# Edge pass: splitting the adjacency block stores into smaller DMAs and re-placing them around the attribute loads on the sync queue

A Trainium2 kernel in raw Bass, reviewed for correctness before it was run.

## The reference

~~~python
import numpy as np
import jax
import jax.numpy as jnp
def _softmax(x, axis=-1):
    return jax.nn.softmax(x, axis=axis)
def _gelu(x):
    return jax.nn.gelu(x, approximate=True)
def _silu(x):
    return jax.nn.silu(x)
def _sigmoid(x):
    return jax.nn.sigmoid(x)
def _layernorm(x, axis=-1, eps=1e-05):
    m = jnp.mean(x, axis=axis, keepdims=True)
    v = jnp.var(x, axis=axis, keepdims=True)
    return (x - m) / jnp.sqrt(v + eps)
def _scatter_add(tgt, idx, src, axis=0):
    return tgt.at[idx].add(src)
def _segment_sum(src, seg, n):
    return jax.ops.segment_sum(src, seg, n)
kernel_name = 'mk_gnn_preln_d2_gnn_r8_d6ea26'
def setup_inputs(seed: int=0):
    np.random.seed(seed)
    _w = jnp.asarray
    def _rec_inputs():
        import jax
        import jax.numpy as jnp
        _gk = jax.random.key(seed)
        x = -0.0001006 + 1 * jax.random.normal(jax.random.fold_in(_gk, 1), (12500, 96), jnp.float32)
        src = jax.random.randint(jax.random.fold_in(_gk, 2), (400000,), 0, 12500, jnp.int32)
        dst = jax.random.randint(jax.random.fold_in(_gk, 3), (400000,), 0, 12500, jnp.int32)
        _o = jnp.argsort(dst, stable=True)
        src = src[_o]
        dst = dst[_o]
        edge_attr_32 = 0.000196303 + 1.00016 * jax.random.normal(jax.random.fold_in(_gk, 11), (400000, 32), jnp.float32)
        edge_weight = jax.random.uniform(jax.random.fold_in(_gk, 13), (400000,), jnp.float32, 0.0, 0.999998)
        return (x, src, dst, edge_attr_32, edge_weight)
    x, src, dst, edge_attr_32, edge_weight = _rec_inputs()
    def _L0_gnn_setup():
        import jax, jax.numpy as jnp
        import numpy as np
        N, E = (6250, 100000)
        ND, ED = (96, 32)
        def _gelu(x):
            return jax.nn.gelu(x, approximate=False)
        key = jax.random.key(seed)
        ks = jax.random.split(key, 16)
        s = lambda fan_in: 1.0 / np.sqrt(fan_in)
        inp = {'x': jax.random.normal(ks[0], (N, ND), jnp.float32), 'edge_index': jax.random.randint(ks[1], (2, E), 0, N, jnp.int32), 'edge_attr': jax.random.normal(ks[2], (E, ED), jnp.float32), 'mW1': jax.random.uniform(ks[3], (ND + ED, ND), jnp.float32, -s(ND + ED), s(ND + ED)), 'mb1': jnp.zeros((ND,), jnp.float32), 'mW2': jax.random.uniform(ks[4], (ND, ND), jnp.float32, -s(ND), s(ND)), 'mb2': jnp.zeros((ND,), jnp.float32), 'gW1': jax.random.uniform(ks[5], (ND + ED, ND), jnp.float32, -s(ND + ED), s(ND + ED)), 'gb1': jnp.zeros((ND,), jnp.float32), 'gW2': jax.random.uniform(ks[6], (ND, 1), jnp.float32, -s(ND), s(ND)), 'gb2': jnp.zeros((1,), jnp.float32), 'uW1': jax.random.uniform(ks[7], (2 * ND, ND), jnp.float32, -s(2 * ND), s(2 * ND)), 'ub1': jnp.zeros((ND,), jnp.float32), 'uW2': jax.random.uniform(ks[8], (ND, ND), jnp.float32, -s(ND), s(ND)), 'ub2': jnp.zeros((ND,), jnp.float32), 'ln_g': jnp.ones((ND,), jnp.float32), 'ln_b': jnp.zeros((ND,), jnp.float32)}
        return inp
    _L0_gnn_all = _L0_gnn_setup()
    _L0_gnn_in = {k: v for k, v in _L0_gnn_all.items() if k in ('mW1', 'mb1', 'mW2', 'mb2', 'gW1', 'gb1', 'gW2', 'gb2', 'uW1', 'ub1', 'uW2', 'ub2', 'ln_g', 'ln_b')}
    del _L0_gnn_all
    def _L1_gnn_setup():
        import jax, jax.numpy as jnp
        import numpy as np
        N = 6250
        E = 100000
        D = 96
        N_LAYER = 2
        def _gcn_conv(x, edge_index, edge_weight, W, b):
            n = x.shape[0]
            h = x @ W
            loop = jnp.arange(n, dtype=edge_index.dtype)
            row = jnp.concatenate([edge_index[0], loop])
            col = jnp.concatenate([edge_index[1], loop])
            w = jnp.concatenate([edge_weight, jnp.ones((n,), h.dtype)])
            deg = jax.ops.segment_sum(w, col, num_segments=n)
            deg_safe = jnp.where(deg > 0, deg, 1.0)
            dinv = jnp.where(deg > 0, jax.lax.rsqrt(deg_safe), 0.0)
            norm = dinv[row] * w * dinv[col]
            msg = norm[:, None] * h[row]
            out = jax.ops.segment_sum(msg, col, num_segments=n)
            return out + b
        key = jax.random.key(seed)
        ks = jax.random.split(key, 12)
        s = 1.0 / np.sqrt(D)
        x = jax.random.normal(ks[0], (N, D), jnp.float32)
        edge_index = jax.random.randint(ks[1], (2, E), 0, N, dtype=jnp.int64)
        edge_weight = jax.random.uniform(ks[2], (E,), jnp.float32)
        return {'x': x, 'edge_index': edge_index, 'edge_weight': edge_weight, 'W0': jax.random.normal(ks[3], (D, D), jnp.float32) * s, 'b0': jnp.zeros((D,), jnp.float32), 'W1': jax.random.normal(ks[4], (D, D), jnp.float32) * s, 'b1': jnp.zeros((D,), jnp.float32), 'Wr0': jax.random.normal(ks[5], (D, D), jnp.float32) * s, 'br0': jax.random.normal(ks[6], (D,), jnp.float32) * 0.01, 'Wr1': jax.random.normal(ks[7], (D, D), jnp.float32) * s, 'br1': jax.random.normal(ks[8], (D,), jnp.float32) * 0.01}
    _L1_gnn_all = _L1_gnn_setup()
    _L1_gnn_in = {k: v for k, v in _L1_gnn_all.items() if k in ('W0', 'b0', 'W1', 'b1', 'Wr0', 'br0', 'Wr1', 'br1')}
    del _L1_gnn_all
    return {'x': x, 'src': src, 'dst': dst, 'edge_attr_32': edge_attr_32, 'edge_weight': edge_weight, 'L0_gnn_mW1': _L0_gnn_in['mW1'], 'L0_gnn_mb1': _L0_gnn_in['mb1'], 'L0_gnn_mW2': _L0_gnn_in['mW2'], 'L0_gnn_mb2': _L0_gnn_in['mb2'], 'L0_gnn_gW1': _L0_gnn_in['gW1'], 'L0_gnn_gb1': _L0_gnn_in['gb1'], 'L0_gnn_gW2': _L0_gnn_in['gW2'], 'L0_gnn_gb2': _L0_gnn_in['gb2'], 'L0_gnn_uW1': _L0_gnn_in['uW1'], 'L0_gnn_ub1': _L0_gnn_in['ub1'], 'L0_gnn_uW2': _L0_gnn_in['uW2'], 'L0_gnn_ub2': _L0_gnn_in['ub2'], 'L0_gnn_ln_g': _L0_gnn_in['ln_g'], 'L0_gnn_ln_b': _L0_gnn_in['ln_b'], 'L1_gnn_W0': _L1_gnn_in['W0'], 'L1_gnn_b0': _L1_gnn_in['b0'], 'L1_gnn_W1': _L1_gnn_in['W1'], 'L1_gnn_b1': _L1_gnn_in['b1'], 'L1_gnn_Wr0': _L1_gnn_in['Wr0'], 'L1_gnn_br0': _L1_gnn_in['br0'], 'L1_gnn_Wr1': _L1_gnn_in['Wr1'], 'L1_gnn_br1': _L1_gnn_in['br1']}
def reference(x, src, dst, edge_attr_32, edge_weight, L0_gnn_mW1, L0_gnn_mb1, L0_gnn_mW2, L0_gnn_mb2, L0_gnn_gW1, L0_gnn_gb1, L0_gnn_gW2, L0_gnn_gb2, L0_gnn_uW1, L0_gnn_ub1, L0_gnn_uW2, L0_gnn_ub2, L0_gnn_ln_g, L0_gnn_ln_b, L1_gnn_W0, L1_gnn_b0, L1_gnn_W1, L1_gnn_b1, L1_gnn_Wr0, L1_gnn_br0, L1_gnn_Wr1, L1_gnn_br1):
    import jax
    import jax.numpy as jnp
    def _L0_gnn_ref(x, edge_index, edge_attr, mW1, mb1, mW2, mb2, gW1, gb1, gW2, gb2, uW1, ub1, uW2, ub2, ln_g, ln_b):
        import jax, jax.numpy as jnp
        import numpy as np
        N, E = (6250, 100000)
        ND, ED = (96, 32)
        def _gelu(x):
            return jax.nn.gelu(x, approximate=False)
        src, dst = (edge_index[0], edge_index[1])
        edge_input = jnp.concatenate([x[src], edge_attr], axis=-1)
        messages = _gelu(edge_input @ mW1 + mb1) @ mW2 + mb2
        gates = jax.nn.sigmoid(_gelu(edge_input @ gW1 + gb1) @ gW2 + gb2)
        aggregated = jax.ops.segment_sum(messages * gates, dst, num_segments=x.shape[0])
        combined = jnp.concatenate([x, aggregated], axis=-1)
        update = _gelu(combined @ uW1 + ub1) @ uW2 + ub2
        h = x + update
        mu = jnp.mean(h, axis=-1, keepdims=True)
        var = jnp.mean(jnp.square(h - mu), axis=-1, keepdims=True)
        return (h - mu) * jax.lax.rsqrt(var + 1e-05) * ln_g + ln_b
    def _L1_gnn_ref(x, edge_index, edge_weight, W0, b0, W1, b1, Wr0, br0, Wr1, br1):
        import jax, jax.numpy as jnp
        import numpy as np
        N = 6250
        E = 100000
        D = 96
        N_LAYER = 2
        def _gcn_conv(x, edge_index, edge_weight, W, b):
            n = x.shape[0]
            h = x @ W
            loop = jnp.arange(n, dtype=edge_index.dtype)
            row = jnp.concatenate([edge_index[0], loop])
            col = jnp.concatenate([edge_index[1], loop])
            w = jnp.concatenate([edge_weight, jnp.ones((n,), h.dtype)])
            deg = jax.ops.segment_sum(w, col, num_segments=n)
            deg_safe = jnp.where(deg > 0, deg, 1.0)
            dinv = jnp.where(deg > 0, jax.lax.rsqrt(deg_safe), 0.0)
            norm = dinv[row] * w * dinv[col]
            msg = norm[:, None] * h[row]
            out = jax.ops.segment_sum(msg, col, num_segments=n)
            return out + b
        layers = ((W0, b0, Wr0, br0), (W1, b1, Wr1, br1))
        for W, b, Wr, br in layers:
            h_in = x
            xc = _gcn_conv(x, edge_index, edge_weight, W, b)
            g = jax.nn.sigmoid(h_in @ Wr + br)
            x = jax.nn.relu((1.0 - g) * h_in + g * xc)
        return x
    edge_index = jnp.stack([src, dst])
    h = jnp.maximum(_layernorm(x, axis=-1), 0.0)
    x = x + _L0_gnn_ref(h, edge_index, edge_attr_32, L0_gnn_mW1, L0_gnn_mb1, L0_gnn_mW2, L0_gnn_mb2, L0_gnn_gW1, L0_gnn_gb1, L0_gnn_gW2, L0_gnn_gb2, L0_gnn_uW1, L0_gnn_ub1, L0_gnn_uW2, L0_gnn_ub2, L0_gnn_ln_g, L0_gnn_ln_b)
    h = jnp.maximum(_layernorm(x, axis=-1), 0.0)
    x = x + _L1_gnn_ref(h, edge_index, edge_weight, L1_gnn_W0, L1_gnn_b0, L1_gnn_W1, L1_gnn_b1, L1_gnn_Wr0, L1_gnn_br0, L1_gnn_Wr1, L1_gnn_br1)
    return x
_drawn_inputs = setup_inputs
def setup_inputs(seed=0):
    import zlib
    import numpy as np
    out = dict(_drawn_inputs(seed))
    spreads = {'L0_gnn_mb1': (0.0, 0.1),
     'L0_gnn_mb2': (0.0, 0.1),
     'L0_gnn_gb1': (0.0, 0.8),
     'L0_gnn_ub1': (0.0, 0.276),
     'L0_gnn_ub2': (0.0, 0.1),
     'L0_gnn_ln_g': (1.0, 0.2),
     'L0_gnn_ln_b': (0.0, 0.1),
     'L1_gnn_b0': (0.0, 0.722),
     'L1_gnn_b1': (0.0, 0.398)}
    factors = {'edge_weight': 30.599,
     'L0_gnn_gW1': 4.739,
     'L0_gnn_gW2': 8.0,
     'L1_gnn_br0': 64.0,
     'L1_gnn_br1': 64.0}
    for name, (base, spread) in spreads.items():
        noise = np.random.default_rng([zlib.crc32(name.encode()), seed]).standard_normal(out[name].shape)
        drawn = base * np.exp(spread * noise) if base else spread * noise
        out[name] = jnp.asarray(drawn.astype(out[name].dtype))
    for name, factor in factors.items():
        out[name] = (out[name] * factor).astype(out[name].dtype)
    return out
~~~

## The kernel before

This version passed the check below.

Parts that the change does not touch are left out, as marked.

~~~python
import contextlib
import concourse.bass as bass
import concourse.mybir as mybir
from concourse.alu_op_type import AluOpType as ALU
F32 = mybir.dt.float32
I32 = mybir.dt.int32
BF16 = mybir.dt.bfloat16
F16 = mybir.dt.float16
ACT = mybir.ActivationFunctionType
AX = mybir.AxisListType
N = 12500
E = 400000
D = 96
ED = 32
P = 128
EPS = 1e-5
TILES_PER_CHUNK = 7
CHUNK = P * TILES_PER_CHUNK
CHUNKS = -(-N // CHUNK)
NODES = CHUNKS * CHUNK
CF = TILES_PER_CHUNK * D
QUAD = 4
GROUP = 8
QUADS_PER_ITER = 4
GROUPS_PER_ITER = 2
TILES_PER_ITER = QUAD * QUADS_PER_ITER
ITERS = -(-E // (P * TILES_PER_ITER))
QUADS = ITERS * QUADS_PER_ITER
GROUPS = ITERS * GROUPS_PER_ITER
TILES = ITERS * TILES_PER_ITER
EDGES = TILES * P
WINDOW = 64
WINDOW_LOG2 = 6
ACC = NODES + WINDOW
GATE_ROW = D
DEG_ROW = D + 1
ACC_ROWS = D + 2
H2 = 2 * D
GB = GROUPS // 4
WEIGHT_LOADS = 17 + QUAD
SETUP_STEPS = 21
POOL_CONSTANTS = 12
COUNT_COPIES = 10
MIX_STEPS = 6
PAD_TILES = (EDGES - E) // P
PAD_GROUPS = -(-(EDGES - E) // (P * GROUP))
QUAD_SPARED = [min(QUAD - 1, max(0, PAD_TILES - QUAD * s)) for s in range(QUADS_PER_ITER)]
GROUP_SPARED = [min(GROUP - 1, max(0, PAD_TILES - GROUP * b)) for b in range(GROUPS_PER_ITER)]
HALF = CHUNK // 2
HALVES = 2 * CHUNKS
BLOCKS = CHUNKS * TILES_PER_CHUNK
FAN = 7
OCTET = 8
WIDTH = 20
UNIT_QUADS = 24
UNIT_OCTETS = UNIT_QUADS // 2
SIDE = QUAD * UNIT_QUADS
UNITS = 16
SIDE_TILES = SIDE * UNITS
SIDE_QUADS = SIDE_TILES // QUAD
OCTETS = SIDE_TILES // OCTET
MAIN_TILES = TILES - SIDE_TILES
STEP_SIZE = (2, 4)
PAIR_GROUPS = sum(STEP_SIZE)
STEP_TILES = max(STEP_SIZE) * GROUP
UNIT_STEPS = 4
UNIT_GROUPS = UNIT_STEPS // 2 * PAIR_GROUPS
MAIN_GROUPS = MAIN_TILES // GROUP
LEAD_GROUPS = MAIN_GROUPS - UNITS * UNIT_GROUPS
LEAD_STEPS = 3
STEPS = LEAD_STEPS + UNIT_STEPS * UNITS
UNIT_SLOTS = [(k, slot) for k in range(LEAD_STEPS, LEAD_STEPS + UNIT_STEPS) for slot in range(STEP_SIZE[k % 2])]
STEPS_OF = [(STEPS + 1) // 2, STEPS // 2]
FANS = UNIT_QUADS * WIDTH
OCTET_FANS = 2 * WIDTH
LAST_PLACE = WIDTH - FAN
BANK_BLOCKS = (24, 25, 24, 25)
BANK_FIRST = (0, 24, 49, 73)
HALF_BLOCKS = BLOCKS // 2
HALF_Z = HALF_BLOCKS * FAN
Z_PAD = HALF_Z + 1
BANK_Z = tuple(b * FAN + (b >= HALF_BLOCKS) for b in BANK_FIRST)
WIDE_Z = BLOCKS * WIDTH
PIECES = 14
PIECE_BLOCKS = BLOCKS // PIECES
PIECE_Z = PIECE_BLOCKS * OCTET_FANS
HALF_PIECES = PIECES // 2
RING = 4
RING_TURNS = 2 * PIECES // RING
MIX_UNITS = HALVES // 2
MIX_AFTER = (2, 6)
MIX_STEPS_AT = (1, 3)
TANH_AFTER = (6, 12)
SEGMENT_AFTER = tuple(-(-(m + 1) * PIECES // UNIT_GROUPS) - 1 for m in range(UNIT_GROUPS))
ADD_PARTS = 6
ADD_PART = UNIT_QUADS // ADD_PARTS
LATE_GROUPS = SIDE_TILES // GROUP
MASKED = MAIN_TILES - SIDE_TILES
PASSES = 2 * (N // WINDOW + 1)
NEVER = 1.0e6
ROUNDER = 12582912.0
CONV_SPARED = [min(GROUP - 1, max(0, PAD_TILES - GROUP * b)) for b in range(LEAD_GROUPS)]
SEG_CREDIT, ACC_CREDIT, SIDE_CREDIT = PAIR_GROUPS, PAIR_GROUPS, 1
BANKS = 3
PARTS = 2 * len(BANK_BLOCKS)
QUAD_PARTS = len(BANK_BLOCKS)
BUILT_CREDIT, EVAC_CREDIT, EATEN_CREDIT, OUT_CREDIT = 2 * QUAD_PARTS, BANKS - 1, RING, 2
BUILD_FROM = ITERS - OCTETS
OCTET_PAIRS = OCTETS // 2
SLICES = BUILD_FROM
SLICE = SIDE_TILES // SLICES
ALL_PREP = 35
UPD_ROWS = D + 3
def after(engine, semaphore, value):
    if not (isinstance(value, int) and value <= 0):
        engine.wait_ge(semaphore, value)
class Steps:
# ... lines 118 to 124 left out
LN_CENTRE = 3
LN_STATS = 6
FIRST_READ = 4
FIRST_STEPS = FIRST_READ + 3
SRC_COPIES = 6
DEG_STEPS = 4
SECOND_X1 = 3
SECOND_CENTRED = SECOND_X1 + LN_CENTRE
SECOND_STEPS = SECOND_CENTRED + 2
COMB_READ = 1
COMB_STEPS = 2
def build(nc, io):
    ctx = contextlib.ExitStack()
    with ctx:
        def sb(name, shape, dt=F32):
            return ctx.enter_context(nc.sbuf_tensor(name, shape, dt))
        def ps(name, columns):
            return ctx.enter_context(nc.psum_tensor(name, [P, columns], F32))
        def sem(name):
            return ctx.enter_context(nc.semaphore(name))
        def dram(name, shape):
            return nc.dram_tensor(name, shape, F32).ap()
        def sb_in(phase, name, shape, dt=F32):
            return phase.enter_context(nc.sbuf_tensor(name, shape, dt))
# ... lines 149 to 155 left out
        feat_src = dram("feat_src", [D, NODES])
        adjacency = [dram(f"adjacency{i}", [HALF_PIECES, P, OCTETS, PIECE_Z]) for i in range(2)]
        feat_keep = [dram(f"feat_keep{l}", [D, NODES]) for l in range(2)]
        rel_keep = dram("rel_keep", [P, 2 * MAIN_TILES])
# ... lines 160 to 397 left out
        mx = {k: sem(f"mix_{k}") for k in ("in", "gate", "tanh", "steps", "done", "out")}
        cb = [{k: sem(f"comb{l}_{k}") for k in ("in0", "in1", "steps", "kept")} for l in range(2)]
        s_x1_in = [sem(f"x1_in{p}") for p in range(2)]
        s_out_t = sem("out_transposed")
# ... lines 402 to 430 left out
        TABLE_SLOTS = [(pb[:, 0:2 * H2], 0, 2), (pb[:, 512:512 + 2 * H2], 2, 2),
                       (sg[0][:, 0:2 * H2], 4, 2), (sg[1][:, 0:H2], 6, 1)]
        out_ps = [sg, table_ps]
        NODE_SLOTS = [(0, 4), (4, 3)]
        def rows_ps(l, p):
            return sg if l == 1 and p == 1 else table_ps
        def node_slot(banks, k, f=D):
            return banks[k // 4][:, f * (k % 4):f * (k % 4 + 1)]
# ... lines 439 to 447 left out
        def is_at(c, *chunks):
            return isinstance(c, int) and c in chunks
        def load_feat(queue, c, p):
            queue.dma_start(feat_in[p], whole_chunk(feat_src, c)).then_inc(s_feat_in[p], 16)
# ... lines 452 to 457 left out
        def wait_apart(eng, semaphore, value):
            eng.wait_ge(semaphore, value)
            if not isinstance(value, int):
                eng.sem_inc(s_passed, 1)
        def load_rounds(eng):
            return eng.value_load(rounds_i[0:1, 0:1], min_val=1, max_val=N // WINDOW + 1)
        def gathered(it, unit, spared):
            return it * (16 * unit) + 16 * (unit - spared)
        def gathers_back(pool, semaphores, counts, s_round):
            pool.inc_swdge_sem(semaphores, counts, mode="sub").then_inc(s_round, 1)
        def edge_pass(eng, rounds, iteration, round_end=None, part=None, round_start=None, alone=0, end=None, turns=False):
            with eng.Fori(0, rounds) as r:
                n0 = eng.snap(r * ITERS)
                o0 = eng.snap(r * OCTETS)
                w0 = eng.snap(r * OCTET_PAIRS)
                def turn(half, h):
                    return ((h, eng.snap(r * (ITERS // 2) + half)),) if turns else ()
# ... lines 475 to 481 left out
                def pair(w, final):
                    for h in range(2):
                        o = eng.snap(w * 2 + h) if not isinstance(w, int) else w * 2 + h
                        last = final and h == 1
                        it = o + BUILD_FROM
                        iteration(it, n0 + it, False, last, (o, eng.snap(o0 + o), h, eng.snap(w0 + w)),
                                  None if last else (o + 1, eng.snap(o0 + o + 1)), *turn(w + BUILD_FROM // 2, h))
                if round_start:
                    round_start(r)
                prepare(0, None)
                for c in range(1, SLICES - 1):
                    prepare(c, None)
                prepare(SLICES - 1, (0, o0))
                for w in range(alone):
                    pair(w, False)
                with eng.Fori(alone, OCTET_PAIRS - 1) as w:
                    pair(w, False)
                pair(OCTET_PAIRS - 1, True)
                if round_end:
                    round_end(r)
# ... lines 502 to 522 left out
        def _(sp):
# ... lines 524 to 527 left out
                            ("upd_bottom", upd_bottom), ("upd_b1", upd_b1), ("upd_w2", upd_w2),
                            ("conv_w0", conv_w[0]), ("conv_w1", conv_w[1]), ("conv_b0", conv_b[0]),
                            ("conv_b1", conv_b[1]), ("mix_b0", mix_b[0]), ("mix_b1", mix_b[1])):
                sp.dma_start(t[:, :], io[name]).then_inc(s_weights, 16)
            for name, t in (("gate_w2", gate_w2), ("gate_b2", gate_b2), ("ln_g", ln_g), ("ln_b", ln_b)):
                sp.dma_start(t[:, :], io[name].partition_broadcast(P)).then_inc(s_weights, 16)
            sp.dma_start(weight[:, :], io["weight"]).then_inc(s_weights, 16)
            sp.wait_ge(s_pool_const, 1)
            for t in range(QUAD):
                sp.dma_start(w_attr[ED * t:ED * (t + 1), H2 * t:H2 * (t + 1)], io["w_attr"]).then_inc(s_weights, 16)
            sp.wait_ge(s_ready, 1)
            rounds = load_rounds(sp)
            def table(c, p):
                sp.wait_ge(s_src_ht, 4 * c + 4)
                sp.dma_start(whole_chunk(feat_src, c), feat_c[p][:, :]).then_inc(s_feat_src[p], 16)
                sp.wait_ge(s_src_ev, SRC_COPIES * c + SRC_COPIES)
                sp.dma_start(chunk(src_table, c), s_c[p][:, :]).then_inc(s_table_out[p], 16)
                sp.dma_start(chunk(h_src, c), hc_c[p]).then_inc(s_h_out[p], 16)
            def source(c, p, pair):
                if not is_at(c, CHUNKS - 2, CHUNKS - 1):
                    sp.wait_ge(s_src, LN_STATS * c + LN_CENTRE)
                    sp.dma_start(x_c[p][:, :], chunk(io["x"], c + 2)).then_inc(s_x_in[p], 16)
                if not is_at(c, 0, 1):
                    table(c - 2, p)
            over_chunks(sp, source)
            table(CHUNKS - 2, CHUNKS % 2)
            table(CHUNKS - 1, (CHUNKS - 1) % 2)
            def store_blocks(o, nb, h, i):
                if i == 0:
                    wait_apart(sp, s_evac, nb * PARTS + (PARTS + EVAC_CREDIT))
                kept = blocks[h][:, :, :].rearrange("p (i c b) z -> p i c (b z)", i=2, c=HALF_PIECES)
                sp.dma_start(adjacency[i][:, :, bass.ds(o, 1), :].rearrange("c p q z -> p c (q z)"),
                             kept[:, i, :, :]).then_inc(s_block_out[h], 16)
            def edges(it, n, first, last, build, ahead, turn):
                h = turn[0]
                if not (isinstance(it, int) and it < 2):
                    for s in range(QUADS_PER_ITER):
                        wait_apart(sp, s_gath[s], gathered(it - 2, QUAD, QUAD_SPARED[s]))
                sp.dma_start(src_ids[h][:, :].rearrange("p (g t) -> p g t", t=GROUP),
                             io["src"][bass.ds(it * GROUPS_PER_ITER, GROUPS_PER_ITER), :, :].rearrange("g p t -> p g t")
                             ).then_inc(s_ids[h], 16)
                for b in range(GROUPS_PER_ITER):
                    if not first:
                        sp.wait_ge(s_attr_mm, QUADS_PER_ITER * (n - 1) + 2 * b + 2)
                    sp.dma_start(attr[b][:, :], chunk(io["attr"], it * 2 + b)).then_inc(s_attr[b], 16)
                    if build:
                        o, nb, h, _ = build
                        if not (isinstance(o, int) and o < 2):
                            store_blocks(o - 2, nb - 2, h, b)
            def load_side_edges(c, done):
                cols = bass.ds(MAIN_TILES + c * SLICE, SLICE)
                sp.dma_start(prep_i[0][:, :], io["src_side"][:, bass.ds(c * SLICE, SLICE)]).then_inc(s_prep_in, 16)
                sp.dma_start(prep_i[1][:, :], io["dst"][:, cols]).then_inc(s_prep_in, 16)
                sp.dma_start(prep_i[2][:, :], io["dst"][0:1, cols].partition_broadcast(P)).then_inc(s_prep_in, 16)
            def keep_side_rel(c, done):
                wait_apart(sp, s_prep, done * ALL_PREP + ALL_PREP)
                sp.dma_start(rel_keep[:, bass.ds(MAIN_TILES + MASKED + c * SLICE, SLICE)],
                             prep_rel[:, :]).then_inc(s_prep_out, 16)
            def edges_start(r):
                wait_apart(sp, s_round[0], r + 1)
            def edges_end(r):
                o0 = sp.snap(r * OCTETS)
                for h in range(2):
                    for i in range(2):
                        store_blocks(OCTETS - 2 + h, o0 + (OCTETS - 2 + h), h, i)
                for h in range(2):
                    wait_apart(sp, s_block_out[h], r * (32 * OCTET_PAIRS) + (32 * OCTET_PAIRS + 32))
            sp.wait_ge(s_never, 1)
            sp.sem_inc(s_prep_out, 16)
            sp.sem_inc(s_built, BUILT_CREDIT)
            sp.sem_inc(s_evac, EVAC_CREDIT)
            for h in range(2):
                sp.sem_inc(s_block_out[h], 32)
            edge_pass(sp, rounds, edges, edges_end, round_start=edges_start, alone=1,
                      part=load_side_edges, end=keep_side_rel, turns=True)
            def store_table(c, l):
                sp.wait_ge(tb[l]["scaled"], 2 * c + 2)
                sp.dma_start(chunk(conv_table[l], c), table_chunk(c)).then_inc(tb[l]["out"], 16)
            def store_feat(c, p):
                sp.wait_ge(s_up_ht, 4 * c + 4)
                sp.dma_start(whole_chunk(feat_keep[0], c), feat_c[p][:, :]).then_inc(s_feat_new[p], 16)
            def update(c, p, pair):
                further = not is_at(c, CHUNKS - 2, CHUNKS - 1)
                if further:
                    sp.wait_ge(s_up_u, c + 1)
                    load_feat(sp, c + 2, p)
                    sp.wait_ge(s_first, FIRST_STEPS * c + FIRST_READ)
                    load_hidden(sp, c + 2, p)
                if not is_at(c, 0, 1):
                    store_feat(c - 2, p)
                    store_table(c - 2, 0)
                sp.wait_ge(s_second, SECOND_STEPS * c + SECOND_X1)
                sp.dma_start(chunk(x1_keep, c), x_c[p][:, :]).then_inc(s_x1_out, 16)
                if further:
                    sp.wait_ge(s_second, SECOND_STEPS * c + SECOND_CENTRED)
                    sp.wait_ge(s_x1_out, 16 * c + 16)
                    load_nodes(sp, c + 2, p)
            for p in range(2):
                sp.wait_ge(s_h_out[p], 16 * (CHUNKS // 2))
            over_chunks(sp, update)
# ... lines 628 to 634 left out
            for l in range(2):
# ... lines 636 to 659 left out
                def conv_unit(u, n0, u0, h0, late, mix, more, s=cv[l], m=mx):
# ... lines 661 to 664 left out
                    for k in range(UNIT_STEPS):
                        if more or k < UNIT_STEPS - 2:
                            step = k + LEAD_STEPS
                            load_step_after(step % 2, u * 2 + step // 2, step, n0, late, u)
                        if mix and k == 1:
                            wait_apart(sp, m["done"], h0 + u * 2 + 2)
                            store_mix_half(u * 2)
# ... lines 672 to 674 left out
                    if mix:
                        wait_apart(sp, m["done"], h0 + u * 2 + 3)
                        store_mix_half(u * 2 + 1)
                sp.sem_inc(cv[l]["seg"], SEG_CREDIT)
                sp.sem_inc(cv[l]["acc"], ACC_CREDIT)
                sp.sem_inc(cv[l]["added"], SIDE_CREDIT)
                sp.sem_inc(cv[l]["eaten"], EATEN_CREDIT)
                sp.sem_inc(cv[l]["out"], OUT_CREDIT)
                if l == 0:
                    sp.sem_inc(mx["done"], 1)
                    sp.sem_inc(mx["out"], 32)
                with sp.Fori(0, passes) as p:
                    wait_apart(sp, s_round[l + 1], p + 1)
# ... lines 688 to 709 left out
                def store_kept(c, p):
                    sp.wait_ge(cb[0]["kept"], c + 1)
                    sp.dma_start(whole_chunk(feat_keep[1], c), h_t[p][0:D, :]).then_inc(s_kept_out[p], 16)
                def store_out(c):
# ... lines 714 to 740 left out
        def _(pool):
# ... lines 742 to 775 left out
            for p in range(2):
                pool.wait_ge(s_table_out[p], 16 * (CHUNKS // 2))
            def gather(it, n, first, last, build, ahead, turn):
                h, loaded = turn
                wait_apart(pool, s_ids[h], 16 * loaded + 16)
# ... lines 781 to 813 left out
            for l in range(2):
                pool.wait_ge(tb[l]["out"], 16 * CHUNKS)
                if l == 1:
                    pool.wait_ge(cb[0]["kept"], CHUNKS)
                def gather_group(n, j, slot, spared, s=cv[l], l=l):
                    wait_apart(pool, s["seg"], n + (SEG_CREDIT - PAIR_GROUPS + 1))
                    for t in range(spared, GROUP):
# ... lines 821 to 824 left out
                        ).then_inc(s_rows[j][slot], 16)
                def gather_step(k, j, m, n0, c0, u=0):
                    wait_apart(pool, s_conv_ids[j], c0 * (16 * STEPS_OF[j]) + m * 16 + 16)
                    for slot in range(STEP_SIZE[j]):
                        g = group_of(k, slot, u)
                        gather_group(n0 + g, j, slot, CONV_SPARED[g] if isinstance(g, int) else 0)
                def conv_unit(u, n0, c0):
                    for k in range(LEAD_STEPS, LEAD_STEPS + UNIT_STEPS):
                        gather_step(k, k % 2, u * 2 + k // 2, n0, c0, u)
# ... lines 834 to 850 left out
        def _(pe):
# ... lines 852 to 887 left out
            def attr_product(n, s, free):
# ... lines 889 to 892 left out
                for h in range(2):
                    last = nc.tensor.matmul(
                        attr_ps[s % 2][:, 512 * h:512 * h + 2 * H2], attr[s // 2][:, P * (s % 2):P * (s % 2 + 1)],
                        w_attr[:, 2 * H2 * h:2 * H2 * (h + 1)], start=True, stop=True)
                last.then_inc(s_attr_mm, 1)
            def bank_free(i):
                if i >= BANKS:
                    return i - BANKS + 1
                return max(j for j in range(PARTS) if j % BANKS == i) + 1 - PARTS
            def load_places(nb):
                wait_apart(pe, s_pick, nb + 1)
                _, places = nc.values_load_multi_w_load_instructions(
                    side_off[0:1, :], engines=[mybir.EngineType.PE], min_val=0, max_val=LAST_PLACE,
                    skip_runtime_bounds_check_because="DVE has bounded them")
                return [(0, *places[0:QUAD - 1]), (0, *places[QUAD - 1:])]
            def build_part(i, nb, places):
                q, b = divmod(i, QUAD_PARTS)
                if b == 0:
                    pe.wait_ge(s_yz, nb * OCTET + QUAD * (q + 1))
                pe.wait_ge(s_evac, nb * PARTS + (EVAC_CREDIT + bank_free(i)))
                m, first, z0 = BANK_BLOCKS[b], BANK_FIRST[b], BANK_Z[b]
                flat = part_bank[i % BANKS][:, 0:WIDTH * m]
# ... lines 915 to 925 left out
                op.then_inc(s_built, 1)
            def edges(it, n, first, last, build, ahead):
                if build:
                    nb = build[1]
# ... lines 930 to 933 left out
                for s in range(QUADS_PER_ITER):
# ... lines 935 to 948 left out
                    if build:
                        build_part(2 * s + 1, nb, places)
            def edges_end(r):
                pe.wait_ge(s_acc, r * GROUPS + GROUPS)
                pe.wait_ge(s_evac, r * (PARTS * OCTETS) + (PARTS * OCTETS + EVAC_CREDIT))
            edge_pass(pe, rounds, edges, edges_end)
            def hidden(c, p, pair):
                pe.wait_ge(s_feat_in[p], 16 * pair + 16)
# ... lines 957 to 994 left out
            for l in range(2):
                pe.wait_ge(tb[l]["scaled"], 2 * CHUNKS)
                def segment(k, j, m, slot, n0, u=0, s=cv[l]):
                    if slot == 0 and k >= 2:
                        pe.wait_ge(s["acc"], n0 + group_of(k - 1, ACC_CREDIT, u))
                    pe.wait_ge(s_rows[j][slot], rows_gathered(m, j, slot))
# ... lines 1001 to 1022 left out
                def conv_unit(u, w, n0, u0, h0, loaded, mix, s=cv[l]):
                    pe.wait_ge(s["out"], u0 + u + (OUT_CREDIT - 1))
                    for i in range(PIECES):
                        piece(w, i, loaded)
                        if i in SEGMENT_AFTER:
                            m = SEGMENT_AFTER.index(i)
                            unit_segment(m, u, n0)
                            if mix and m in MIX_AFTER:
                                mix_products(h0 + (u * 2 + MIX_AFTER.index(m)))
                def conv_pair(v, n0, u0, h0, r0, mix):
# ... lines 1033 to 1035 left out
                with pe.Fori(0, passes) as p:
                    n0, u0 = pe.snap(p * MAIN_GROUPS), pe.snap(p * UNITS)
                    c0 = conv_pass(p, l, passes)
                    h0, r0 = pe.snap(c0 * HALVES), pe.snap(c0 * (UNITS // 2))
                    wait_apart(pe, s_round[l + 1], p + 1)
                    for k in range(LEAD_STEPS):
# ... lines 1042 to 1047 left out
                def combine(c, p, pair, l=l):
                    if l == 0:
                        pe.wait_ge(cb[0]["kept"], c + 1)
                        table_rows(c, p, 1)
                    else:
# ... lines 1053 to 1059 left out
        def _(act):
# ... lines 1061 to 1068 left out
            act.wait_ge(s_bias, 5)
            def copy_transposed(c, p, pair, semaphore, kept):
                for k0, k1 in ((0, 4), (4, TILES_PER_CHUNK)):
                    nc.scalar.activation(h_t[p][0:D, P * k0:P * k1], pa[0:D, P * k0:P * k1], ACT.Copy).then_inc(semaphore, 1)
                after(act, kept[p], 16 * pair)
                for k0, k1 in ((0, 4), (4, TILES_PER_CHUNK)):
                    nc.scalar.activation(by_tile(feat_c[p][:, :])[:, k0:k1, :],
# ... lines 1076 to 1088 left out
                copy_transposed(c, p, pair, s_src_ht, s_feat_src)
                if not is_at(c, 0):
                    evacuate(c - 1, 1 - p, pair - (1 - p))
            act.wait_ge(s_setup, SETUP_STEPS)
            over_chunks(act, source)
            evacuate(CHUNKS - 1, (CHUNKS - 1) % 2, CHUNKS // 2 - 1)
            act.wait_ge(s_ready, 1)
            rounds = load_rounds(act)
            def gelu(n, s):
                act.wait_ge(s_added, QUADS_PER_ITER * n + s + 1)
                flat = hid[s][:, :, :].rearrange("p t f -> p (t f)")
                nc.scalar.activation(flat, flat, ACT.Gelu).then_inc(s_gelu, 1)
            def tanh(n, s, free):
                act.wait_ge(s_dotted, QUADS_PER_ITER * n + s + 1)
                if free:
                    act.wait_ge(s_gated, QUADS_PER_ITER * n + s - 1)
                nc.scalar.activation(gate_t[s % 2][:, :], logit[s % 2][:, :], ACT.Tanh,
                                     bias=gate_b2_half[:, 0:1], scale=0.5).then_inc(s_tanh, 1)
            def weigh(n, s):
                act.wait_ge(s_gcol, QUADS_PER_ITER * n + s + 1)
                m = msg[s % 2]
                for t in range(QUAD):
                    op = nc.scalar.activation(m[:, t, 0:D], hid[s][:, t, 0:D], ACT.Copy, scale=m[:, t, GATE_ROW:GATE_ROW + 1])
                op.then_inc(s_gated, 1)
            def keep_part(i, nb, h, w):
                q, b = divmod(i, QUAD_PARTS)
                if i == 0:
                    act.wait_ge(s_block_out[h], w * 32 + 32)
                act.wait_ge(s_built, nb * PARTS + (i + 1 + BUILT_CREDIT))
                m, first = BANK_BLOCKS[b], BANK_FIRST[b]
                nc.scalar.activation(
                    blocks[h][:, first:first + m, WIDTH * q:WIDTH * (q + 1)],
                    part_bank[i % BANKS][:, 0:WIDTH * m].rearrange("p (b w) -> p b w", w=WIDTH),
                    ACT.Copy).then_inc(s_evac, 1)
            def edges(it, n, first, last, build, ahead):
                if first:
                    gelu(n, 0)
                    gelu(n, 1)
                    tanh(n, 0, False)
                for s in range(QUADS_PER_ITER):
                    weigh(n, s)
                    if build:
                        keep_part(2 * s, *build[1:])
                    if s + 1 < QUADS_PER_ITER:
                        tanh(n, s + 1, not (first and s == 0))
                    elif not last:
                        tanh(n + 1, 0, True)
                    if s + 2 < QUADS_PER_ITER:
                        gelu(n, s + 2)
                    elif not last:
                        gelu(n + 1, s + 2 - QUADS_PER_ITER)
                    if build:
                        keep_part(2 * s + 1, *build[1:])
            act.wait_ge(s_added, 1)
            for p in range(2):
# ... lines 1144 to 1153 left out
            act.wait_ge(s_rel_out, 32)
            edge_pass(act, rounds, edges, lambda r: act.wait_ge(s_acc, r * GROUPS + GROUPS),
                      end=prepared)
            def hidden(c):
# ... lines 1158 to 1161 left out
                                         ACT.Gelu, bias=upd_b1[:, 0:1]).then_inc(s_up_g, 1)
                nc.scalar.activation(u_t[GATE_ROW:ACC_ROWS, :], acc[GATE_ROW:ACC_ROWS, bass.ds(c * CHUNK, CHUNK)],
                                     ACT.Copy).then_inc(s_up_g, 1)
            def new_h(c, p, pair):
                act.wait_ge(s_up_t, c + 1)
                after(act, tb[0]["mm"], c - 1)
                copy_transposed(c, p, pair, s_up_ht, s_feat_new)
            def update(c, p, pair):
                if not is_at(c, CHUNKS - 1):
                    hidden(c + 1)
                if not is_at(c, 0):
                    new_h(c - 1, 1 - p, pair - (1 - p))
                act.wait_ge(s_second, SECOND_STEPS * c + SECOND_CENTRED)
                nc.scalar.activation(m_c[:, :], q_c[p], ACT.Square).then_inc(s_second_sq, 1)
            for p in range(2):
                act.wait_ge(s_feat_src[p], 16 * (CHUNKS // 2))
                load_feat(act, p, p)
                load_nodes(act, p, p)
            act.wait_ge(s_ones, 1)
            hidden(0)
            over_chunks(act, update)
            new_h(CHUNKS - 1, (CHUNKS - 1) % 2, CHUNKS // 2 - 1)
            passes = load_passes(act)
            for l in range(2):
                act.wait_ge(tb[l]["scaled"], 2 * CHUNKS)
                if l == 0:
                    for h in range(2):
                        act.wait_ge(s_block_out[h], rounds * (32 * OCTET_PAIRS) + 32)
                        act.wait_ge(s_feat_new[h], 16 * (CHUNKS // 2))
                else:
                    for p in range(2):
                        act.wait_ge(s_kept_out[p], 16 * (CHUNKS // 2))
                def load_piece(w, i, u, nu, s=cv[l]):
                    slot = (PIECES * w + i) % RING
                    act.wait_ge(s["eaten"], nu * PIECES + (i - RING + 1 + EATEN_CREDIT))
                    act.dma_start(ring[slot][:, :, :],
                                  adjacency[i // HALF_PIECES][i % HALF_PIECES, :, bass.ds(u * UNIT_OCTETS, UNIT_OCTETS), :]
                                  ).then_inc(s_ring[slot], 16)
                def mix_tanh(h, m=mx, l=l):
                    act.wait_ge(m["gate"], h + 1)
                    nc.scalar.activation(mix_c, gate_ps, ACT.Tanh, bias=mix_b_half[l][:, 0:1],
                                         scale=0.5).then_inc(m["tanh"], 1)
                def conv_unit(u, w, u0, h0, mix, more, s=cv[l]):
                    nu = act.snap(u0 + u)
                    for i in range(RING, PIECES):
                        load_piece(w, i, u, nu)
                        if mix and i in TANH_AFTER:
                            mix_tanh(h0 + (u * 2 + TANH_AFTER.index(i)))
                    if more:
                        for i in range(RING):
                            load_piece(w + 1, i, u + 1, nu + 1)
                    act.wait_ge(s["eaten"], nu * PIECES + (PIECES + EATEN_CREDIT))
                    act.wait_ge(s["added"], nu + SIDE_CREDIT)
                    nc.scalar.activation(side_out, side_ps[w], ACT.Copy,
                                         scale=side_flag[0:D, 0:1]).then_inc(s["out"], 1)
# ... lines 1217 to 1231 left out
                if l == 0:
                    def keep(c, p, pair):
                        act.wait_ge(cb[0]["steps"], COMB_STEPS * c + COMB_STEPS)
                        after(act, tb[1]["mm"], c - 1)
                        after(act, s_kept_out[p], 16 * pair)
                        nc.scalar.activation(h_t[p][0:D, :], pre_c[p], ACT.Relu).then_inc(cb[0]["kept"], 1)
                    over_chunks(act, keep)
        @block.vector
        def _(dve):
# ... lines 1241 to 1312 left out
            assert do.n == SETUP_STEPS
            dve.sem_inc(s_ready, 1)
            over_chunks(dve, source, begin=1)
            new_source(CHUNKS - 1, (CHUNKS - 1) % 2)
# ... lines 1317 to 1343 left out
            dve.wait_ge(s_ready, 1)
            rounds = load_rounds(dve)
            v.tensor_tensor(by_group, by_group, first_base[:, :].unsqueeze(2).to_broadcast([P, GROUPS, GROUP]),
                            ALU.subtract).then_inc(s_window, 1)
# ... lines 1348 to 1358 left out
            def add(it, n, s):
                i = QUADS_PER_ITER * n + s
                dve.wait_ge(s_gath[s], gathered(it, QUAD, QUAD_SPARED[s]))
                dve.wait_ge(s_attr_mm, i + 1)
                pair = hid[s][:, :, :].rearrange("p (b t) f -> p b (t f)", b=2)
                v.tensor_tensor(pair, attr_ps[s % 2][:, :].rearrange("p (b c) -> p b c", b=2)[:, :, 0:2 * H2], pair,
# ... lines 1365 to 1374 left out
            def gate(it, n, s, free):
# ... lines 1376 to 1383 left out
                v.tensor_scalar(m[:, :, GATE_ROW], gate_t[s % 2][:, :], 0.5, 0.5, ALU.mult, ALU.add).then_inc(s_gcol, 1)
            def pick_sides(o, nb):
                cols = bass.ds(o * OCTET, OCTET)
                dve.wait_ge(s_built, nb * PARTS + (BUILT_CREDIT - PARTS + 1))
                v.tensor_copy(side_now[:, 0:4, :], side_res[:, 0:4, cols])
                v.tensor_copy(side_now[:, 4, :], side_z[:, cols])
                v.tensor_copy(side_off[0:1, :].rearrange("p (q t) -> p q t", q=2),
                              side_res[0:1, 4, cols].rearrange("p (q t) -> p q t", q=2)[:, :, 1:QUAD]).then_inc(s_pick, 1)
            def spread_sides(q, t0, nb):
                if q == 0 and t0 == 0:
                    dve.wait_ge(s_pick, nb + 1)
                if t0 == 0:
                    dve.wait_ge(s_built, nb * PARTS + (QUAD_PARTS * (q - 1) + BUILT_CREDIT))
                for t in (t0, t0 + 1):
                    place = side_now[:, 4, QUAD * q + t:QUAD * q + t + 1]
# ... lines 1399 to 1406 left out
            def window_sum(it, n, g, first):
                add_window(it, n, g, ACC_ROWS, first, s_seg, QUADS_PER_ITER * n + 2 * g + 2, s_acc)
            def edges(it, n, first, last, build, ahead):
                if first:
                    add(it, n, 0)
# ... lines 1412 to 1532 left out
            dve.wait_ge(s_rel_out, 32)
            dve.wait_ge(s_prep_out, rounds * (16 * SLICES) + 16)
            def dinv_of(c, k=0, m=TILES_PER_CHUNK):
                return dinv[:, bass.ds(c * TILES_PER_CHUNK + k, m)]
# ... lines 1537 to 1607 left out
            for l in range(2):
# ... lines 1609 to 1612 left out
                def spread_group(n, j, slot, s=cv[l]):
# ... lines 1614 to 1619 left out
                    v.tensor_tensor(conv_s[j][slot], conv_s[j][slot],
                                    conv_wt[j][:, cols].unsqueeze(2).to_broadcast([P, GROUP, WINDOW]),
                                    ALU.mult).then_inc(s["weighted"], 1)
                def spread_step(k, j, m, slot, n0, c0, u=0):
                    if slot == 0:
                        dve.wait_ge(s_conv_edges[j], c0 * (32 * STEPS_OF[j]) + m * 32 + 32)
                    spread_group(n0 + group_of(k, slot, u), j, slot)
                def add_group(k, j, slot, n0, late, chained, u=0, s=cv[l]):
# ... lines 1628 to 1651 left out
                def mix(h, hn, s=mx, l=l):
# ... lines 1653 to 1669 left out
                    v.tensor_tensor(mix_a, mix_a, own, ALU.add).then_inc(s["done"], 1)
                def conv_unit(u, n0, u0, h0, c0, late, with_sides, with_mix, more):
                    nu = dve.snap(u0 + u)
                    done = 0
# ... lines 1674 to 1739 left out
                if l == 0:
                    scale_table(CHUNKS - 1, (CHUNKS - 1) % 2, 1)
                    dve.wait_ge(cb[0]["kept"], CHUNKS)
                else:
                    final(CHUNKS - 1, (CHUNKS - 1) % 2, (CHUNKS - 1) // 2)
def kernel(x, src, dst, edge_attr_32, edge_weight, **w):
# ... lines 1746 to 1788 left out
    for name, a in arrays.items():
        a = np.ascontiguousarray(a)
        in_map["in_" + name] = a
        io[name] = nc.dram_tensor("in_" + name, a.shape, mybir.dt.from_np(a.dtype), kind="ExternalInput").ap()
    io["out"] = nc.dram_tensor("out_nodes", [CHUNKS, P, CF], F32, kind="ExternalOutput").ap()
# ... lines 1794 to 1797 left out
~~~

## The change

In the edge pass the sync engine stores each finished octet of side-edge blocks to DRAM, between the loads of source ids and edge attributes. This version cuts each of the two stores per octet into a four-piece and a three-piece DMA. One part is issued one attribute product before the attribute buffer frees, and the other just after the attribute load, so that no single large store stands in front of a load the tensor engine needs. The completion counts of `s_block_out` move from 32 to `STORED = 64` per octet on every engine that uses them.

~~~diff
--- before.py
+++ after.py
@@ -84,8 +84,10 @@
 PIECES = 14
 PIECE_BLOCKS = BLOCKS // PIECES
 PIECE_Z = PIECE_BLOCKS * OCTET_FANS
 HALF_PIECES = PIECES // 2
+STORE_PIECES = (0, 4, HALF_PIECES)
+STORED = 2 * 2 * 16
 RING = 4
 RING_TURNS = 2 * PIECES // RING
 MIX_UNITS = HALVES // 2
 MIX_AFTER = (2, 6)
@@ -551,14 +553,15 @@
                     table(c - 2, p)
             over_chunks(sp, source)
             table(CHUNKS - 2, CHUNKS % 2)
             table(CHUNKS - 1, (CHUNKS - 1) % 2)
-            def store_blocks(o, nb, h, i):
-                if i == 0:
+            def store_blocks(o, nb, h, i, k):
+                if i == 0 and k == 0:
                     wait_apart(sp, s_evac, nb * PARTS + (PARTS + EVAC_CREDIT))
                 kept = blocks[h][:, :, :].rearrange("p (i c b) z -> p i c (b z)", i=2, c=HALF_PIECES)
-                sp.dma_start(adjacency[i][:, :, bass.ds(o, 1), :].rearrange("c p q z -> p c (q z)"),
-                             kept[:, i, :, :]).then_inc(s_block_out[h], 16)
+                c0, c1 = STORE_PIECES[k], STORE_PIECES[k + 1]
+                sp.dma_start(adjacency[i][c0:c1, :, bass.ds(o, 1), :].rearrange("c p q z -> p c (q z)"),
+                             kept[:, i, c0:c1, :]).then_inc(s_block_out[h], 16)
             def edges(it, n, first, last, build, ahead, turn):
                 h = turn[0]
                 if not (isinstance(it, int) and it < 2):
                     for s in range(QUADS_PER_ITER):
@@ -566,15 +569,18 @@
                 sp.dma_start(src_ids[h][:, :].rearrange("p (g t) -> p g t", t=GROUP),
                              io["src"][bass.ds(it * GROUPS_PER_ITER, GROUPS_PER_ITER), :, :].rearrange("g p t -> p g t")
                              ).then_inc(s_ids[h], 16)
                 for b in range(GROUPS_PER_ITER):
+                    store = build and not (isinstance(build[0], int) and build[0] < 2)
+                    if store:
+                        o, nb, h, _ = build
+                        sp.wait_ge(s_attr_mm, QUADS_PER_ITER * (n - 1) + 2 * b + 1)
+                        store_blocks(o - 2, nb - 2, h, b, 0)
                     if not first:
                         sp.wait_ge(s_attr_mm, QUADS_PER_ITER * (n - 1) + 2 * b + 2)
                     sp.dma_start(attr[b][:, :], chunk(io["attr"], it * 2 + b)).then_inc(s_attr[b], 16)
-                    if build:
-                        o, nb, h, _ = build
-                        if not (isinstance(o, int) and o < 2):
-                            store_blocks(o - 2, nb - 2, h, b)
+                    if store:
+                        store_blocks(o - 2, nb - 2, h, b, 1)
             def load_side_edges(c, done):
                 cols = bass.ds(MAIN_TILES + c * SLICE, SLICE)
                 sp.dma_start(prep_i[0][:, :], io["src_side"][:, bass.ds(c * SLICE, SLICE)]).then_inc(s_prep_in, 16)
                 sp.dma_start(prep_i[1][:, :], io["dst"][:, cols]).then_inc(s_prep_in, 16)
@@ -588,17 +594,18 @@
             def edges_end(r):
                 o0 = sp.snap(r * OCTETS)
                 for h in range(2):
                     for i in range(2):
-                        store_blocks(OCTETS - 2 + h, o0 + (OCTETS - 2 + h), h, i)
+                        for k in range(2):
+                            store_blocks(OCTETS - 2 + h, o0 + (OCTETS - 2 + h), h, i, k)
                 for h in range(2):
-                    wait_apart(sp, s_block_out[h], r * (32 * OCTET_PAIRS) + (32 * OCTET_PAIRS + 32))
+                    wait_apart(sp, s_block_out[h], r * (STORED * OCTET_PAIRS) + (STORED * OCTET_PAIRS + STORED))
             sp.wait_ge(s_never, 1)
             sp.sem_inc(s_prep_out, 16)
             sp.sem_inc(s_built, BUILT_CREDIT)
             sp.sem_inc(s_evac, EVAC_CREDIT)
             for h in range(2):
-                sp.sem_inc(s_block_out[h], 32)
+                sp.sem_inc(s_block_out[h], STORED)
             edge_pass(sp, rounds, edges, edges_end, round_start=edges_start, alone=1,
                       part=load_side_edges, end=keep_side_rel, turns=True)
             def store_table(c, l):
                 sp.wait_ge(tb[l]["scaled"], 2 * c + 2)
@@ -1112,9 +1119,9 @@
                 op.then_inc(s_gated, 1)
             def keep_part(i, nb, h, w):
                 q, b = divmod(i, QUAD_PARTS)
                 if i == 0:
-                    act.wait_ge(s_block_out[h], w * 32 + 32)
+                    act.wait_ge(s_block_out[h], w * STORED + STORED)
                 act.wait_ge(s_built, nb * PARTS + (i + 1 + BUILT_CREDIT))
                 m, first = BANK_BLOCKS[b], BANK_FIRST[b]
                 nc.scalar.activation(
                     blocks[h][:, first:first + m, WIDTH * q:WIDTH * (q + 1)],
@@ -1185,9 +1192,9 @@
             for l in range(2):
                 act.wait_ge(tb[l]["scaled"], 2 * CHUNKS)
                 if l == 0:
                     for h in range(2):
-                        act.wait_ge(s_block_out[h], rounds * (32 * OCTET_PAIRS) + 32)
+                        act.wait_ge(s_block_out[h], rounds * (STORED * OCTET_PAIRS) + STORED)
                         act.wait_ge(s_feat_new[h], 16 * (CHUNKS // 2))
                 else:
                     for p in range(2):
                         act.wait_ge(s_kept_out[p], 16 * (CHUNKS // 2))
~~~

## The check

The check is the build for the chip, then a run in the instruction-level simulator with its race detector on. The run must end, and the outputs must be finite and agree with the reference within bounds. The ways it can end:

A. it passes
B. a data race: two accesses to the same memory (SBUF, PSUM or DRAM) that nothing orders, a PSUM bank conflict among them
C. a semaphore race: a wait that different increments can meet, or an increment or clear that is not ordered with a wait and can change what the wait sees
D. deadlock or hang: instructions wait on each other for ever, whether the build finds the cycle, the simulator stops, or the run times out
E. NaN or inf turns up in an output or on the way
F. wrong values: finite, but they differ from the reference by more than the check allows
G. a read of memory that was never written or still holds another tile's data, or an access out of bounds
H. the build refuses the kernel: no space, an operand or instruction that the hardware rules do not allow, or a check of the builder such as low-precision accumulation
I. the chip stops the program with an error

## The review, before the run

**Counts on `s_block_out[h]`.** An octet now raises it by 2 (i) × 2 (k) × 16 = 64, which is `STORED`.
- The credit is `sem_inc(s_block_out[h], STORED)`. ACT's `keep_part` waits for `w * STORED + STORED`: pair 0 passes on the credit, and pair 1 needs 128, so all four DMAs of pair 0.
- Stores of pair w on half h are issued only after `s_evac` shows all eight parts of that octet. ACT writes those parts only after its own wait for w, so no later increment can fill an earlier wait.
- OCTETS = 192 and OCTET_PAIRS = 96, so one round adds 6144. `edges_end` waits for 6144(r+1)+64 and ACT waits for `rounds * 6144 + 64` before reading adjacency. Both equal the full total.
- Iterations store octets 0 to 189 (o from 2 to 191, stored as o-2). `edges_end` stores 190 and 191, now with `for k in range(2)`. That gives 96 octets per half.
- 6208 is not a new scale: `s_gath` reaches about 64 × 196 = 12544.

**Buffer `blocks[h]`.** ACT writes it and the SP DMAs read it. The `s_evac` wait now runs only for `i == 0 and k == 0`. That is the first of the four in SP program order, both in `edges` (b=0, k=0 first) and in `edges_end`, so the other three are covered. Reuse is ordered by the 64-step wait above.

**DRAM adjacency.** `STORE_PIECES = (0, 4, 7)` splits the seven pieces into [0:4) and [4:7), disjoint and complete. The same slice is applied to `adjacency[i]` and to `kept[:, i, c0:c1, :]`, giving [128, 4, 280] and [128, 3, 280] on both sides. The rank and the dynamic `bass.ds(o, 1)` are as before. Partitions stay the outer dimension, and the piece step stays inside a partition on the SBUF side. The next round rewrites only after `edges_end`.

**The new wait.** `s_attr_mm >= 4(n-1) + 2b + 1` is one less than the wait that still guards the attribute load, and PE alone raises the semaphore in order. It paces the store and orders nothing. It cannot be unreachable if the later, larger wait is reachable. A build iteration has it ≥ 4, and the first store is at it = 6, so n-1 is never negative.

**Order inversion on SP.** This place deserves the least trust. The wait for octet nb-2's evacuation now stands before `attr[0]` of iteration n is loaded; before, it stood after.
- A hang needs `keep_part(7)` of octet nb-2 to depend on that load. ACT runs it at the end of iteration n-2, after `tanh(n-1, 0)` and `gelu(n-1, 1)`.
- Those need attribute products of iteration n-1 only. SP loaded both attribute buffers of n-1 before entering iteration n.
- PE's `build_part` 7 is in its iteration n-2 and needs evacuation of part 4 (`bank_free(7)` = 5). DVE's `spread_sides` for the next octet waits on parts already built.
- No cycle closes. The `b == 1` wait, 4(n-1)+3, is likewise below the existing 4(n-1)+4.

**Attribute buffer.** `attr[b]` is still overwritten only after `4(n-1) + 2b + 2`, so both of its products are done.

**Build.** `store` is false when `build` is None or for integer o < 2. `o, nb, h, _` is unpacked only when `store` holds and is used in the same trip. A register wait before a DMA on SP is a form that already built. No PSUM access, arithmetic or dtype changes.

**Residual risk.** An unseen engine could still wait on `s_block_out` with the old 32. The readers of `blocks` and adjacency shown here are SP and ACT, and all their counts were changed.

Chances: A 0.90, B 0.03, C 0.02, D 0.025, E 0.003, F 0.008, G 0.004, H 0.008, I 0.002.

Forecast: A.

## The result

The version passed the check. It also gave the right result on a Trainium2 chip.

## Which parts matter

Each of these was run through the same check:

- the change without its part at lines 1116 to 1189 (from `act.wait_ge(s_block_out[h], w * 32 + 32)`) of the kernel before: failed with a data race ("RaceCondition: Single-core race (core 0) / WRITE(blocks1) without proper synchronization with prior op READ(blocks1) that updates blocks_kept1 to 6144, but this WRITE only waited on blocks_kept1 >= 6128. The prior op is SDMA packets on HWDGE queue of SP (qSPDynamicHW) engines 0,1,2,3,4,5,6,7,8,9,10,11,12,13,14,15 (#1441 on engine 0). / Prior Instruction I-589 :  SP DMACopy out=[dt.float32@adjacency1_set+27578040:[[53760, 128], [6881280, 3], [1, 280]]] in=[dt.float32@blocks1_set+3080:[[3920, 128], [280, 3], [1, 280]]] queue=qSPDynamicHW mode=Copy oob_is_e")

## Why

**The count on `s_block_out[h]` (the message calls it `blocks_kept1` for h = 1).** `blocks[h]` is written by ACT in `keep_part` and read by the SP stores. What stops ACT from overwriting a block still being stored is `act.wait_ge(s_block_out[h], w * STORED + STORED)`.

- The credit is 64, and each octet adds 2 × 2 × 16 = 64. After pair 94 the count is 64 + 95 × 64 = 6144.
- For pair 95 the wait asks for 95 × 64 + 64 = 6144, so all four stores of the previous octet on that half are in.
- No later store can fill the wait early. `store_blocks` for an octet starts behind its `s_evac` wait, and ACT evacuates that octet only after passing its own wait.
- This also answers the DMA page of the Trainium skill, which warns that DMAs in flight on one semaphore can fill a partial count. Here the wait is for the total of everything issued.

**The run with a part left out decides this point.** It kept both ACT waits at 32 per octet while SP posted 64.

- The reported read is the store at offset 27578040 of `adjacency1`, which is 4 × 6881280 + 189 × 280. That is octet 189 (pair 94, h = 1), the second half of the pieces, i = 1.
- Its final count is 6144, exactly what the full version waits for before the next write to `blocks1`, octet 191.
- The literal wait in that run was 95 × 32 + 32 = 3072, which is already met after pair 46.
- The message says 6128, a number that no printed ACT wait names. It is the count after the i = 1, k = 0 store, which SP now issues just before the `attr[1]` load. A likely reading is that the detector credits ACT with knowing, through PE or DVE, that this load and what preceded it in the queue had finished. Lines that would confirm the chain are left out.
- The run reverted both ACT waits together. The message concerns `keep_part`; the wait before the convolution's loads, `rounds * (STORED * OCTET_PAIRS) + STORED`, was not tested alone.

**Store against evacuation.** Only the first of an octet's four stores waits on `s_evac`: `if i == 0 and k == 0:`. In both `edges` and `edges_end` that store comes first in SP's program order. Guarding another one instead would let the first store read blocks that ACT has not finished (not run).

**The evacuation wait now stands ahead of the `attr[0]` load.** In code order, ACT raises the last `s_evac` of octet nb-2 at the end of its iteration n-2, after `tanh(n + 1, 0, True)` and `gelu` on the first two quads of n-1. SP reaches its wait in iteration n, after loading ids and both attribute buffers of n-1. On the printed lines ACT therefore needs nothing SP has yet to issue; many of the PE and DVE lines in between are left out. The passing run shows no hang.

**The new wait, `QUADS_PER_ITER * (n - 1) + 2 * b + 1`.** It only paces the store. The attribute buffer is still guarded by `+ 2 * b + 2`, so both products of the old contents are done before it is reloaded.

**The slices.** `(0, 4, HALF_PIECES)` covers 0–3 and 4–6 once each, applied alike to `adjacency[i]` and `kept`. The printed pattern agrees: three pieces, source offset 3080 = 1960 + 4 × 280.

**Other small slips (not run).** Leaving the credit at 32 with ACT waiting for 64 would stop ACT before octet 0, whose stores SP issues only after ACT evacuates it: a hang. Dropping the `k` loop in `edges_end` would break the call, since `k` has no default.

The evidence does not show whether the new placement is faster, nor what the early wait or the split contributes alone.

## On a chip

The version also gave the right result on a Trainium2 chip, so for those inputs no fault was seen there; one run does not try every DMA timing. By the DMA page of the Trainium skill, DMAs issued by one engine need not complete in order, so safety rests on the full 64-count waits in the code rather than on the stores' place in the queue.

## The review in hindsight

The forecast was right. The deciding step was "An octet now raises it by 2 (i) × 2 (k) × 16 = 64, which is `STORED`", followed by checking the credit, `keep_part`, `edges_end` and ACT's final wait against that number.

The run with a part left out shows that the version needs ACT's side of this count, and its reported 6144 is the value the same arithmetic gives for pair 95. The review listed a stale 32 only as residual risk and did not work out what it would do, a race that lets ACT write while the last store is still reading.

The place named as deserving the least trust, the evacuation wait moved ahead of `attr[0]`, was rightly traced back to loads of iteration n-1. How far PE may run ahead cannot be confirmed from the printed PE lines; the argument there stands on SP having loaded n-1 already.

## What to carry to other kernels

When one DMA is split into several on the same semaphore, recount everything that uses it: the starting credit, every wait on every engine, the end-of-round total and the wait of later phases. A wait left at the old step is met too early and falls further behind each trip; here it asked for 3072 where 6144 was due, and the check reported a data race. Wait for the full count of all DMAs issued, since partial counts do not say which data has landed, and check that no later DMA on the same semaphore can fill that wait early; here none can be issued before that wait has passed.
